# A change to a kernel

A Trainium2 kernel in raw Bass. Each change is traced through the code before it is run; then its result is given, and at the end why.

## The kernel

This version passes the check below. Parts that the changes do not touch are left out, as marked.

~~~python
from contextlib import ExitStack
import concourse.bass as bass
from concourse import mybir
F32 = mybir.dt.float32
F16 = mybir.dt.float16
BF16 = mybir.dt.bfloat16
I32 = mybir.dt.int32
ACT = mybir.ActivationFunctionType
ALU = mybir.AluOpType
AX = mybir.AxisListType
P = 128
MB = 128
EPS = 1e-5
WSCALE = 256.0
QSCALE = 16.0
MASKED = -1.0e30
TAKEN = -1.0e30
UNROLL = 4
def at(t, n=1):
    return bass.ds(t, n)
def flamingo_moe_block(nc, x, ctxT, mask, g_xattn, g_ffn, wqT, q_b, wkT, k_b, wvT, v_b, gate_w, w1, w2, out):
    B, L, D = x.shape
    LK = mask.shape[1]
    H, HD = 16, D // 16
    E, _, F = w1.shape
    NT = B * L // P
    TB = L // P
    KD = D // P
    KF = F // P
    HG = P // HD
    NG = H // HG
    RG = 4
    PW = 2 * LK
    SW = 2 * PW
    HR = H // RG
    HK = H * LK
    NC = -(-HK // P)
    TAIL = HK - (NC - 1) * P
    VW = HD + 1
    CH = 3
    head0 = [min(P * c // LK, H - CH) for c in range(NC)]
    NP = B * L * 2 // (2 * MB)
    NU = 2 * NP + E - 1
    NJ = NP + E - 1
    EP = 3
    EU = 2 * EP
# ... lines 47 to 50 left out
    RW = D + 1 + E
    TOK = slice(D, D + 1)
    WTS = slice(D + 1, RW)
    NS = 4
    CAP = B * L + MB
    DUMP = E * CAP
    GT = UNROLL
    CONSTS = 11
    WS = 2
    AHEAD = 4
    POOL_LOW = (2, 6, 10)
    PIECE = 256
    WCH = 4 * E
    LG = SW
    LO = H * VW
    xs = nc.dram_tensor("token_rows", [E * CAP + MB, RW], I32).ap()
    with ExitStack() as ctx:
        def sb(name, shape, dt):
            return ctx.enter_context(nc.sbuf_tensor(name, shape, dt))
        def ps(name, shape, dt=F32):
            return ctx.enter_context(nc.psum_tensor(name, shape, dt))
        def sem(name):
            return ctx.enter_context(nc.semaphore(name))
        X = sb("X", [P, NT, D], F32)
        W = sb("W", [P, WCH + AHEAD, 2, F], F16)
        Wf = W[:, :, :, :].rearrange("p n s f -> p (n s f)").bitcast(F32).rearrange("p (n f) -> p n f", f=F)
# ... lines 77 to 81 left out
        rows = sb("rows", [P, 2 * GT, RW], F32)
# ... lines 83 to 90 left out
        def setup_view(n, where="probT"):
            room, o = lent[where]
            lent[where][1] = o + n
            assert o + n <= room.shape[1]
            return room[:, o:o + n]
# ... lines 96 to 132 left out
        before = sb("before", [P, P], BF16)
# ... lines 134 to 186 left out
        blk_e = sb("blk_e", [1, NJ], I32)
        blk_r = sb("blk_r", [1, NU], I32)
        padrow = sb("padrow", [1, E], F32)
        padi = sb("padi", [1, E], I32)
        pT = ps("pT", [P, 512])
        pS = ps("pS", [P, 4, 512])
# ... lines 193 to 254 left out
        rstd2_done = sem("rstd2_done")
        xn2_ready = sem("xn2_ready")
        xbT_hi = sem("xbT_hi")
        held_made = sem("held_made")
# ... lines 259 to 261 left out
        logit_sb = sem("logit_sb")
        w_hi = sem("w_hi")
        w_scaled = sem("w_scaled")
        w_lo = sem("w_lo")
        w_lo_v = sem("w_lo_v")
        route_done = sem("route_done")
        gap_ready = sem("gap_ready")
        exp_ready = sem("exp_ready")
        pick_ready = sem("pick_ready")
        rank_ps = sem("rank_ps")
        rank_used = sem("rank_used")
        slots_ready = sem("slots_ready")
        rows_sent = [sem(f"rows_sent{i}") for i in range(GT)]
        zero_made = sem("zero_made")
        dump_sent = sem("dump_sent")
        final_done = sem("final_done")
        blk_ready = sem("blk_ready")
        w1_copied = sem("w1_copied")
        early_made = sem("early_made")
        early_ready = sem("early_ready")
        rows_late = sem("rows_late")
        pads_sent = sem("pads_sent")
        xbT_ps = sem("xbT_ps")
        xbT_sb = sem("xbT_sb")
        h_ps = sem("h_ps")
        h_act = sem("h_act")
        h_hi = sem("h_hi")
        h_lo = sem("h_lo")
        h_used = sem("h_used")
        y_sb = sem("y_sb")
        tokens_made = sem("tokens_made")
        share_done = sem("share_done")
        first_share = sem("first_share")
        row_meta = sem("row_meta")
        meta_done = sem("meta_done")
        w_in = [sem(f"w_in{i}") for i in range(2)]
        xb_in = [sem(f"xb_in{i}") for i in range(2)]
        y_out = [sem(f"y_out{i}") for i in range(2)]
        x1_sent = sem("x1_sent")
        def some(count):
            return not isinstance(count, int) or count > 0
        def attention_steps(eng, step):
            for s in range(NT + 2 * UNROLL):
                step(s, s % UNROLL, s // UNROLL - 2 if s >= 2 * UNROLL else None)
        def pool_makes(j):
            return 0 if j == NT - 1 else 2 if j in POOL_LOW else 1
        def by_pool(j):
            return sum(pool_makes(n) for n in range(j + 1))
        def by_vector(j):
            return 2 * (j + 1) - by_pool(j)
        def live(t):
            return not isinstance(t, int) or 0 <= t < NT
        def late(t):
            return isinstance(t, int) and t >= NT - GT
        def batch_of(eng, t):
            return t // TB if isinstance(t, int) else eng.snap(t // TB)
        block = ctx.enter_context(nc.Block())
        @block.sync
        def _(sp):
# ... lines 321 to 332 left out
            def load_expert(e):
                if some(e * 16):
                    sp.wait_ge(w_in[0], e * 16)
                sp.dma_start(Wf[:, at(e * 4 + AHEAD, 2), :], w1r[:, at(e), :, :].rearrange("p o k f -> p (o k) f")
                             ).then_inc(w_in[0], 16)
                if some(e * 16):
                    sp.wait_ge(w_in[1], e * 16)
                sp.dma_start(Wf[:, at(e * 4 + AHEAD + 2, 2), :].rearrange("p c (f d) -> p c f d", d=D),
                             w2r[:, at(e), :, :, :].rearrange("p o c f d -> p (o c) f d")).then_inc(w_in[1], 16)
            load_expert(0)
            with sp.Fori(1, E) as e:
                load_expert(e)
            outr = out[0:B * L, :].rearrange("(t p) d -> p t d", p=P)
            for t in range(NT):
                sp.wait_ge(x1_done, t + 1)
                sp.dma_start(outr[:, t, :], X[:, t, :]).then_inc(x1_sent, 16)
            r = sp.alloc_register("row")
            def load_rows(i):
                if i > 1:
                    sp.wait_ge(xbT_ps, i - 1)
                    sp.wait_ge(meta_done, 3 * (i - 1))
                for h, n in enumerate(units[i]):
                    sp.reg_load(r, blk_r[0:1, n:n + 1])
                    sp.dma_start(xb[:, i % 2, h, :].bitcast(I32), xs[at(sp.snap(r, min_val=0, max_val=DUMP), MB), :]).then_inc(xb_in[i % 2], 16)
            sp.wait_ge(early_ready, 1)
            for k in range(GT):
                sp.wait_ge(rows_sent[k], 32 * (NT // GT - 1))
            load_rows(0)
            load_rows(1)
            sp.wait_ge(blk_ready, 1)
            sp.wait_ge(dump_sent, 32)
            for e in range(E):
                if e == E // 2:
                    for i in range(2, EP):
                        load_rows(i)
                sp.reg_load(r, padi[0:1, e:e + 1])
                sp.dma_start(xs[at(sp.snap(r, min_val=0, max_val=(E - 1) * CAP + B * L), MB), :], zrows.bitcast(I32)).then_inc(pads_sent, 16)
            sp.wait_ge(pads_sent, 16 * E)
            sp.wait_ge(blk_ready, 3)
            sp.wait_ge(rows_late, 32 * GT)
            for i in range(EP, NJ):
                load_rows(i)
            sp.wait_ge(x1_sent, 16 * NT)
            for a in range(2):
                sp.wait_ge(y_out[a], sent[NJ - 1 if (NJ - 1) % 2 == a else NJ - 2])
        @block.gpsimd
        def _(pool):
            pool.memset(ident[:, :], 0.0).then_inc(const_made, 1)
            pool.memset(ident16[:, :], 0.0).then_inc(const_made, 1)
            pool.memset(neghalf[:, :], -0.5).then_inc(const_made, 1)
            pool.memset(ones[:, :], 1.0).then_inc(const_made, 1)
            pool.memset(wscale[:, :], WSCALE).then_inc(const_made, 1)
            pool.memset(before[:, :], 1.0).then_inc(const_made, 1)
            pool.memset(headm[:, :, :], 1.0).then_inc(const_made, 1)
# ... lines 387 to 420 left out
            pool.tensor_scalar(desc[:, :], iota_i[:, 1, 0:E], -1.0, float(E), ALU.mult, ALU.add).then_inc(chunk_made, 1)
            pool.tensor_scalar(eoff[:, :], iota_i[:, 1, 0:E], float(CAP), None, ALU.mult).then_inc(chunk_made, 1)
            pool.tensor_scalar(eoffd[:, :], iota_i[0:1, 1, 0:E], float(CAP), -float(DUMP), ALU.mult, ALU.add).then_inc(chunk_made, 1)
            pool.tensor_copy(estep[:, :], iota_i[0:1, 1, 0:E]).then_inc(chunk_made, 1)
            pool.tensor_copy(rstep[:, :], iota_i[0:1, 0, :]).then_inc(chunk_made, 1)
            pool.iota(tokens[:, :], pattern=[[P, NT]], base=0, channel_multiplier=1).then_inc(tokens_made, 1)
            def inverse_deviation(c):
                q = slice(c * NT // 4, (c + 1) * NT // 4)
                pool.wait_ge(mv1_done, (c + 1) * NT // 4)
                pool.tensor_scalar(ve1[:, q], mv1[:, q, 1], EPS, None, ALU.add).then_inc(ve1_done, 1)
                pool.wait_ge(ve1_done, c + 1)
                pool.tensor_tensor(rstd1[:, q], ve1[:, q], neghalf[:, q], ALU.pow).then_inc(rstd1_done, 1)
                pool.tensor_scalar(nmean1[:, q], mv1[:, q, 0], -1.0, None, ALU.mult).then_inc(nmean1_done, 1)
                pool.wait_ge(rstd1_done, c + 1)
                pool.wait_ge(nmean1_done, c + 1)
                pool.tensor_tensor(shift1[:, q], nmean1[:, q], rstd1[:, q], ALU.mult).then_inc(shift1_done, 1)
# ... lines 437 to 440 left out
                for h in range(2):
                    pool.tensor_tensor(
                        kbd[:, 1, g, h, :].rearrange("p (j k) -> p j k", j=2),
                        kTs[:, h, g, LK:2 * LK].rearrange("p (o k) -> p o k", o=1).broadcast_to([P, 2, LK]),
                        pairm[:, :, :].broadcast_to([P, 2, LK]), ALU.mult).then_inc(kbd_done, 1)
            def stand_in_rows():
                pool.wait_ge(q_ps, NT)
                pool.memset(zrows, 0.0).then_inc(zero_made, 1)
                pool.memset(upto[:, :, :], 1.0).then_inc(zero_made, 1)
                pool.wait_ge(zero_made, 2)
                pool.affine_select(out=upto[:, :, :], in_=upto[:, :, :], compare_op=ALU.is_ge, fill=0.0, base=0,
                                   pattern=[[1, E], [-1, E]], channel_multiplier=0).then_inc(zero_made, 1)
                pool.iota(zrows[:, TOK].bitcast(I32), pattern=[[0, 1]], base=B * L, channel_multiplier=1).then_inc(zero_made, 1)
            def stand_in_sent():
                pool.wait_ge(zero_made, 4)
                pool.dma_start(xs[DUMP:DUMP + MB, :], zrows.bitcast(I32)).then_inc(dump_sent, 16)
                pool.dma_start(out[B * L:B * L + P, :], zrows[:, 0:D]).then_inc(dump_sent, 16)
            def scatter(k, g, ways=(0, 1)):
                for c in ways:
                    pool.indirect_dma_start(
                        out=xs[:, :], out_offset=bass.IndirectOffsetOnAxis(ap=sloti[:, g % 2, c, k:k + 1], axis=0),
                        in_=rows[:, g % 2 * GT + k, :].bitcast(I32), in_offset=None).then_inc(rows_late if g == NT // GT - 1 else rows_sent[k], 16)
            def deviation(s, u):
                t, a = s - 3, (u + 1) % 2
                if live(t):
                    pool.wait_ge(mv2_done, t + 1)
                    if some(t - 1):
                        pool.wait_ge(xn2_ready, t - 1)
                    pool.tensor_scalar(ve2[:, a, :], mv2[:, a, 1:2], EPS, None, ALU.add).then_inc(ve2_done, 1)
                    pool.wait_ge(ve2_done, t + 1)
                    pool.tensor_tensor(rstd2[:, a, :], ve2[:, a, :], neghalf[:, 0:1], ALU.pow).then_inc(rstd2_done, 1)
            def scatter_while_last_tile(s, u, grp):
                pool.wait_ge(xn2_ready, NT - 2)
                pool.wait_ge(slots_ready, grp + 1)
                pool.wait_ge(row_meta, grp * 2 + 2)
                pool.wait_ge(held_made, grp)
                pool.tensor_tensor(held[:, :], neghalf[:, 0:1], neghalf[:, 0:1], ALU.mult).then_inc(held_made, 1)
                scatter(0, grp)
                scatter(1, grp)
                pool.wait_ge(xn2_ready, NT - 1)
                scatter(2, grp, (0,))
                deviation(s, u)
                scatter(2, grp, (1,))
                pool.wait_ge(xn2_ready, NT)
                scatter(3, grp)
            def step(s, u, grp):
                if s == NT + 1:
                    stand_in_rows()
                    stand_in_sent()
                if s == NT + 2:
                    scatter_while_last_tile(s, u, grp)
                    return
                if s >= 3 * GT and s < (NT // GT + 1) * GT and u == 0:
                    pool.wait_ge(xn2_ready, s - GT)
                    scatter(2, s // GT - 3)
                    scatter(3, s // GT - 3)
                early_group = grp is not None and grp < NT // GT - 2
                if grp is not None and u == (3 if early_group else 2):
                    pool.wait_ge(xn2_ready, min(s - GT, NT))
                    pool.wait_ge(slots_ready, grp + 1)
                    pool.wait_ge(row_meta, grp * 2 + 2)
                    if grp > 0:
                        pool.wait_ge(held_made, grp)
                    pool.tensor_tensor(held[:, :], neghalf[:, 0:1], neghalf[:, 0:1], ALU.mult).then_inc(held_made, 1)
                    scatter(0, grp)
                    scatter(1, grp)
                if grp is not None and not early_group and u == 3 and s != NT + 3:
                    pool.wait_ge(xn2_ready, min(s - GT, NT))
                    scatter(2, grp)
                    pool.wait_ge(xn2_ready, min(s - GT + 1, NT))
                    scatter(3, grp)
                if s == 1:
                    for c in range(1, 4):
                        inverse_deviation(c)
                deviation(s, u)
                j = s - WS
                if live(j) and pool_makes(j):
                    pool.wait_ge(w_scaled, j + 1)
                    for c in (1, 0)[:pool_makes(j)]:
                        for n in range(0, F, PIECE):
                            ins = pool.tensor_tensor(W[:, j * 2 + c, 1, n:n + PIECE], Wf[:, j * 2 + c + AHEAD, n:n + PIECE],
                                                     W[:, j * 2 + c, 0, n:n + PIECE], ALU.subtract)
                        ins.then_inc(w_lo, 1)
            attention_steps(pool, step)
            pool.wait_ge(x1_sent, 16 * NT)
            pool.wait_ge(dump_sent, 32)
            for i in range(NJ):
# ... lines 528 to 530 left out
                for h, n in enumerate(units[i]):
                    pool.wait_ge(y_sb, n + 1)
                    pool.indirect_dma_start(
                        out=out[:, :], out_offset=bass.IndirectOffsetOnAxis(ap=blk_tok[:, n:n + 1], axis=0),
                        in_=yb[:, i % 2, h, :], in_offset=None, compute_op=ALU.add).then_inc(y_out[i % 2], 16)
        @block.scalar
        def _(act):
# ... lines 538 to 556 left out
            def normalise(t):
                act.wait_ge(shift1_done, 1 if t < NT // 4 else 4)
                if some(t - 1):
                    act.wait_ge(xnT_ps, t - 1)
                act.activation(xn[:, t % 2, :], X[:, t, :], ACT.Identity, scale=rstd1[:, t:t + 1],
                               bias=shift1[:, t:t + 1]).then_inc(xn_ready, 1)
            normalise(0)
            def step(s, u, grp):
                def probabilities_out(t, r):
                    act.wait_ge(pt_ps, t * 3 + r + 1)
                    if r == 0:
                        if some(t):
                            act.wait_ge(o_ps, t)
                    lo_c, hi_c = 4 * r, min(4 * r + 4, NC)
                    full = hi_c if hi_c < NC else NC - 1
                    last = act.activation(probT[:, lo_c * P:full * P], pP[:, r % 2, 0:(full - lo_c) * P], ACT.Copy)
                    if hi_c == NC:
                        last = act.activation(probT[0:TAIL, full * P:NC * P],
                                              pP[0:TAIL, r % 2, (full - lo_c) * P:(NC - lo_c) * P], ACT.Copy)
                    last.then_inc(pt_sb, 1)
                def weight_high(j, c):
                    act.activation(W[:, j * 2 + c, 0, :], Wf[:, j * 2 + c + AHEAD, :],
                                   ACT.Copy, scale=WSCALE).then_inc(w_hi, 1)
                if live(s - 3):
                    probabilities_out(s - 3, 0)
# ... lines 582 to 598 left out
                if live(j):
                    act.wait_ge(w_in[j % 2], j * 8 + 16 - j % 2 * 8)
                    if j >= AHEAD // 2:
                        act.wait_ge(w_lo, by_pool(j - AHEAD // 2))
                        if by_vector(j - AHEAD // 2) > 0:
                            act.wait_ge(w_lo_v, by_vector(j - AHEAD // 2))
                    weight_high(j, 1)
                    weight_high(j, 0)
# ... lines 607 to 628 left out
                if live(j) and pool_makes(j):
                    act.wait_ge(w_hi, j * 2 + 2)
                    for c in (1, 0)[:pool_makes(j)]:
                        last = act.activation(Wf[:, j * 2 + c + AHEAD, :], Wf[:, j * 2 + c + AHEAD, :],
# ... lines 633 to 636 left out
            def gelu(i):
                for n in range(first_step[i], first_step[i + 1]):
                    act.wait_ge(h_ps, n + 1)
                    if n + 1 > NS:
                        act.wait_ge(h_lo, n + 1 - NS)
                    act.activation(hid[:, n % NS, :], hbank[n % NS][:, 0:512], ACT.Gelu_apprx_tanh,
                                   scale=1.0 / WSCALE).then_inc(h_act, 1)
            def y_copy(i):
                if i == 0:
                    act.wait_ge(rows_late, 32 * GT)
                act.wait_ge(h_used, first_step[i + 1])
                act.wait_ge(meta_done, 3 * (i + 1))
                if i > 1:
                    act.wait_ge(y_out[i % 2], sent[i - 2])
                for h, n in enumerate(units[i]):
                    act.activation(yb[:, i % 2, h, :], ybank[i % 2][:, h * D:(h + 1) * D], ACT.Copy,
                                   scale=blk_w[:, n:n + 1]).then_inc(y_sb, 1)
            def x_high(i):
                n = len(units[i]) * D
                act.wait_ge(xbT_ps, i + 1)
                if i > 1:
                    act.wait_ge(h_ps, first_step[i - 1])
                act.activation(xbT[:, i % 2, 0:n], tbank[i % 2][:, 0:n], ACT.Copy).then_inc(xbT_hi, 1)
# ... lines 660 to 669 left out
        def _(pe):
# ... lines 671 to 685 left out
            def values_spread():
                pe.wait_ge(vaug_done, B)
                pe.wait_ge(chunk_made, -(-(LK + P) // LK))
                pe.wait_ge(const_made, CONSTS)
                for c in range(NC):
                    r0 = P * c % LK
                    o = c % (NC // 2) * B * CH * VW
                    mm = pe.matmul(pP[:, c // (NC // 2), o:o + B * CH * VW].rearrange("p (b n) -> p b n", b=B),
                                   spread[0:LK, r0:r0 + P],
                                   vaug[0:LK, :, head0[c]:head0[c] + CH, :].rearrange("p b h w -> p b (h w)"),
                                   start=True, stop=True)
                mm.then_inc(vc_ps, 1)
            def step(s, u, grp):
                tp, ap = s - 3, (u + 1) % 2
                def probabilities(r):
                    if some(tp * 3 + max(r - 1, 0)):
                        pe.wait_ge(pt_sb, tp * 3 + max(r - 1, 0))
                    for c in range(4 * r, min(4 * r + 4, NC)):
                        n = P if c < NC - 1 else TAIL
                        mm = pe.transpose(pP[0:n, r % 2, (c - 4 * r) * P:(c - 4 * r + 1) * P],
                                          prob[:, ap, c * P:c * P + n], ident[:, :])
                    mm.then_inc(pt_ps, 1)
                def values(r):
                    pe.wait_ge(pt_sb, tp * 3 + r + 1)
                    for c in range(4 * r, min(4 * r + 4, NC)):
                        n = P if c < NC - 1 else TAIL
                        mm = pe.matmul(pO[:, head0[c] * VW:(head0[c] + CH) * VW], probT[0:n, c * P:(c + 1) * P],
                                       vbd[0:n, at(b), c, :].rearrange("p o n -> p (o n)"),
                                       start=(c == 0), stop=(c == NC - 1), skip_group_check=True)
                    return mm
# ... lines 716 to 723 left out
                if live(t):
                    pe.wait_ge(xn2_ready, t + 1)
                    pe.wait_ge(xnT_lo, min(s, NT) if isinstance(s, int) else s)
                    if some(NG * min(s, NT) if isinstance(s, int) else NG * s):
                        pe.wait_ge(q_lo, NG * min(s, NT) if isinstance(s, int) else NG * s)
                    for k in range(KD):
                        mm = pe.transpose(pT[:, k * P:(k + 1) * P], rows[:, r, k * P:(k + 1) * P], ident[:, :])
# ... lines 731 to 776 left out
                if grp is not None and u == 1:
                    pe.wait_ge(pick_ready, grp + 1)
                    pe.wait_ge(shift_done, 2 * min(s - 1, NT) if isinstance(s, int) else (s - 1) * 2)
                    for k in range(GT + 1):
                        for m in range(min(k, GT)):
# ... lines 782 to 809 left out
            pe.wait_ge(w_lo, by_pool(NT - 1))
            pe.wait_ge(w_lo_v, by_vector(NT - 1))
            ereg = [pe.alloc_register(f"block_expert{a}") for a in range(2)]
            expert = {}
            def load_x(i):
                w = len(units[i]) * P
                pe.wait_ge(xb_in[i % 2], sent[i])
                if i > 1:
                    pe.wait_ge(xbT_sb, i - 1)
                for h in range(len(units[i])):
                    for k in range(KD):
                        mm = pe.transpose(tbank[i % 2][:, k * w + h * P:k * w + (h + 1) * P],
                                          xb[:, i % 2, h, k * P:(k + 1) * P], ident[:, :])
                mm.then_inc(xbT_ps, 1)
            def expert_of(i):
                if i == EP:
                    pe.wait_ge(blk_ready, 3)
                pe.reg_load(ereg[i % 2], blk_e[0:1, i:i + 1])
                return pe.snap(ereg[i % 2], min_val=0, max_val=E - 1)
# ... lines 829 to 878 left out
        def _(dve):
            def statistics(c):
                dve.wait_ge(x_in[c], 16)
                for t in range(c * NT // 4, (c + 1) * NT // 4):
                    dve.bn_stats(stat1[:, t, :], X[:, t, :]).then_inc(stat1_done, 1)
                for t in range(c * NT // 4, (c + 1) * NT // 4):
                    dve.wait_ge(stat1_done, t + 1)
                    dve.bn_aggr(mv1[:, t, :], stat1[:, t, :]).then_inc(mv1_done, 1)
            statistics(0)
            dve.wait_ge(kT_hi, 1)
            dve.tensor_tensor(kTs[:, 1, :, :], kTf[:, :, :], kTs[:, 0, :, :], ALU.subtract).then_inc(kT_lo, 1)
            dve.wait_ge(head_made, 2)
            dve.tensor_reduce(pairm[:, :, 0], headm[:, :, 0].rearrange("p (r j) -> p j r", j=2), AX.X, ALU.add).then_inc(pair_made, 1)
            dve.wait_ge(wq_hi, 1)
            dve.scalar_tensor_tensor(out=wqs[:, 1, :, :], in0=wq[:, :, :], scalar=QSCALE, in1=wqs[:, 0, :, :],
                                     op0=ALU.mult, op1=ALU.subtract).then_inc(wq_lo, 1)
            dve.wait_ge(v_ps, 1)
            dve.wait_ge(const_made, CONSTS)
# ... lines 897 to 899 left out
            dve.wait_ge(tanh_done, 1)
            dve.tensor_scalar(gffn[:, :], gains[:, 3:4], 1.0 / WSCALE, None, ALU.mult).then_inc(final_done, 1)
            dve.wait_ge(final_done, 1)
            dve.wait_ge(qb_done, 1)
            SELECT = 11
            SHARE = 14
            ROUTE = 20
            def wide(v):
                return v.rearrange("p (t o) -> p t o", o=1).broadcast_to([P, GT, E])
            def select_experts(g, t0):
                R, V = rt, rv
                base = g * ROUTE
                n = 0
                def done(ins):
                    nonlocal n
                    n += 1
                    ins.then_inc(route_done, 1)
                def after():
                    dve.wait_ge(route_done, base + n)
# ... lines 919 to 945 left out
                if g > 0:
                    dve.wait_ge(exp_ready, g)
                dve.tensor_tensor(V["gap"][:, :], V["m2"][:, :], V["m1"][:, :], ALU.subtract).then_inc(gap_ready, 1)
                yield
                done(dve.tensor_tensor(R["eq"][:, :, :], R["rest"][:, :, :], wide(V["m2"][:, :]), ALU.is_equal))
# ... lines 951 to 964 left out
            def share_out(g, t0, n):
                R, V = rt, rv
                base = g * ROUTE
                def done(ins):
                    nonlocal n
                    n += 1
                    ins.then_inc(route_done, 1)
                def after():
                    dve.wait_ge(route_done, base + n)
                oh1 = chosen[:, 0, at(t0, GT), :]
                oh2 = chosen[:, 1, at(t0, GT), :]
                dve.wait_ge(exp_ready, g + 1)
                done(dve.tensor_scalar(V["ws"][:, :], V["odds"][:, :], 1.0, None, ALU.add))
                yield
                after()
                done(dve.reciprocal(V["rws"][:, :], V["ws"][:, :]))
                yield
                after()
                dve.tensor_scalar(comb[:, 0, :], V["rws"][:, :], gffn[:, 0:1], None, ALU.mult).then_inc(first_share, 1)
                yield
                done(dve.scalar_tensor_tensor(out=comb[:, 1, :], in0=V["odds"][:, :], scalar=gffn[:, 0:1],
# ... lines 986 to 993 left out
            def read_ranks(g, t0, n):
                R = rt
                dve.wait_ge(rank_ps, g + 1)
                dve.wait_ge(s_ps, min(t0 + 2 * UNROLL + 1, NT))
                dve.tensor_tensor(R["rank"][:, :, :], pR[:, 0:GT * E].rearrange("p (t e) -> p t e", t=GT),
                                  count[:, :].rearrange("p (o e) -> p o e", o=1).broadcast_to([P, GT, E]), ALU.add).then_inc(route_done, 1)
                yield
                dve.wait_ge(route_done, g * ROUTE + n + 1)
                dve.tensor_tensor(count[:, :], pR[:, GT * E:(GT + 1) * E], count[:, :], ALU.add).then_inc(rank_used, 1)
                yield
            def give_slots(g, t0):
                R = rt
# ... lines 1006 to 1009 left out
                def done(ins):
                    nonlocal n
                    n += 1
                    ins.then_inc(route_done, 1)
                def after():
                    dve.wait_ge(route_done, base + n)
# ... lines 1016 to 1029 left out
                yield
                rec = rows[:, g % 2 * GT:(g % 2 + 1) * GT, :]
                dve.wait_ge(share_done, g * 2 + 2)
                dve.wait_ge(tokens_made, 1)
                dve.tensor_copy(rec[:, :, TOK].bitcast(I32), tokens[:, at(t0, GT)].rearrange("p (t o) -> p t o", o=1)).then_inc(row_meta, 1)
                yield
                dve.tensor_tensor(rec[:, :, WTS], R["w1"][:, :, :], R["w2"][:, :, :], ALU.add).then_inc(row_meta, 1)
                yield
                after()
                dve.tensor_scalar(sloti[:, g % 2, :, :], slot[:, :, :], 0.0, None, ALU.add).then_inc(slots_ready, 1)
                yield
                assert n == ROUTE, n
            def block_diagonal_keys():
                dve.wait_ge(kT_lo, 1)
                dve.wait_ge(pair_made, 1)
                for g in range(NG):
                    for h in range(2):
                        dve.tensor_tensor(
                            kbd[:, 0, g, h, :].rearrange("p (j k) -> p j k", j=2),
                            kTs[:, h, g, 0:LK].rearrange("p (o k) -> p o k", o=1).broadcast_to([P, 2, LK]),
                            pairm[:, :, :].broadcast_to([P, 2, LK]), ALU.mult).then_inc(kbd_done, 1)
                dve.wait_ge(mask_in, 16)
                dve.tensor_scalar(maskrow[:, :, 0, :], maski[:, :, :],
                                  0.0, MASKED, ALU.is_gt, ALU.mult).then_inc(mask_done, 1)
            def block_diagonal_values():
                dve.wait_ge(vc_ps, 1)
                dve.wait_ge(chunk_made, -(-(LK + P) // LK) + 2 * NC + 10)
                for b in range(B):
                    for n in range(2):
                        hc = NC // 2
                        src = pP[:, n, 0:hc * B * CH * VW].rearrange("p (c b h w) -> p b c h w", b=B, c=hc, h=CH)
                        dve.tensor_tensor(vbd[:, b, n * hc:(n + 1) * hc, :].rearrange("p c (h w) -> p c h w", h=CH),
                                          src[:, b, :, :, :],
                                          chunkm[:, n * hc:(n + 1) * hc, :].rearrange("p c (h o) -> p c h o", o=1).broadcast_to(
                                              [P, hc, CH, VW]), ALU.mult).then_inc(vbd_done, 1)
            SPREAD = NT // GT - 2
            now = iter(())
            def route():
                next(now, None)
            def route_all():
                for _ in now:
                    pass
            def share_and_slots(g, t0):
                if g < SPREAD:
                    yield from read_ranks(g, t0, SELECT)
                    yield from share_out(g, t0, SELECT + 1)
                else:
                    yield from share_out(g, t0, SELECT)
                    yield from read_ranks(g, t0, SHARE)
                yield from give_slots(g, t0)
            def step(s, u, grp):
                nonlocal now
                if grp is not None and grp < SPREAD and u == 2:
                    now = share_and_slots(grp, grp * GT)
                t, a = s - 2, u % 2
                if live(t):
                    dve.wait_ge(s_ps, t + 1)
                    scores = pS[:, :, 0:SW].rearrange("p r (h k) -> p r h k", h=HR)
                    shifted = prob[:, a, :].rearrange("p (r h k) -> p r h k", r=RG, h=HR)
                    peak = mx[:, a, :].rearrange("p (r h) -> p r h", r=RG)
                    dve.tensor_reduce(peak, scores, AX.X, ALU.max).then_inc(max_done, 2)
                    route()
                    dve.wait_ge(max_done, t * 2 + 2)
                    if some(t * 3 - 3):
                        dve.wait_ge(pt_ps, t * 3 - 3)
                    def shift(r0):
                        dve.tensor_tensor(shifted[:, r0:r0 + 2, :, :], scores[:, r0:r0 + 2, :, :],
                                          peak[:, r0:r0 + 2, :].rearrange("p r (h o) -> p r h o", o=1).broadcast_to([P, 2, HR, LK]),
                                          ALU.subtract).then_inc(shift_done, 1)
                    shift(0)
                    route()
                t, a = s, u % 2
                if live(t):
                    dve.wait_ge(xnT_hi, t + 1)
                    dve.tensor_tensor(xnT[:, a, 1, :, :], pT[:, 0:KD * P].rearrange("p (k n) -> p k n", k=KD),
                                      xnT[:, a, 0, :, :], ALU.subtract).then_inc(xnT_lo, 1)
                    route()
                if s == 1:
                    statistics(2)
                t, a = s - 2, u % 2
                if live(t):
                    shift(2)
                    route()
                t, a, r = s - 4, u % 2, (s - 4) % (2 * GT)
                if live(t):
                    dve.wait_ge(rstd2_done, t + 1)
                    if t >= 2 * GT:
                        dve.wait_ge(xn2T_ps, t - 2 * GT + 1)
                        dve.wait_ge(rows_sent[t % GT], 32 * (t // GT - 1))
                    dve.tensor_scalar(rows[:, r, 0:D], X[:, at(t), :].rearrange("p o d -> p (o d)"), mv2[:, a, 0:1],
                                      rstd2[:, a, :], ALU.subtract, ALU.mult).then_inc(xn2_ready, 1)
                    route()
                t, a = s - 3, (u + 1) % 2
                if live(t):
                    dve.wait_ge(o_ps, t + 1)
                    heads = pO[:, 0:H * VW].rearrange("p (h w) -> p h w", h=H)
                    dve.reciprocal(rsum[:, a, :], heads[:, :, HD]).then_inc(rsum_done, 1)
                    route()
                    dve.wait_ge(rsum_done, t + 1)
                    dve.tensor_tensor(att[:, :].rearrange("p (h w) -> p h w", h=H), heads[:, :, 0:HD],
                                      rsum[:, a, :].rearrange("p (h o) -> p h o", o=1).broadcast_to([P, H, HD]),
                                      ALU.mult).then_inc(att_done, 1)
                    route()
                    dve.wait_ge(att_done, t + 1)
                    dve.wait_ge(xn_ready, t + 1)
                    xt = X[:, at(t), :].rearrange("p o d -> p (o d)")
                    dve.scalar_tensor_tensor(out=xt, in0=att[:, :], scalar=gains[:, 2:3], in1=xt,
                                             op0=ALU.mult, op1=ALU.add).then_inc(x1_done, 1)
                    route()
                    n = dve.snap(t + 1)
                    dve.wait_ge(const_made, CONSTS)
                    dve.wait_ge(x1_done, n)
                    dve.bn_stats(stat2[:, a, :], xt).then_inc(stat2_done, 1)
                    route()
                    n = dve.snap(t + 1)
                    dve.wait_ge(const_made, CONSTS)
                    dve.wait_ge(stat2_done, n)
                    dve.bn_aggr(mv2[:, a, :], stat2[:, a, :]).then_inc(mv2_done, 1)
                    route()
                if u == 1:
                    route_all()
                if isinstance(s, int) and s == 0:
                    block_diagonal_keys()
                t, a = s, u % 2
                if live(t):
                    dve.wait_ge(q_hi, NG * (t + 1))
                    for g in range(NG):
                        dve.scalar_tensor_tensor(out=qT[:, a, 1, g, :], in0=pQ[:, g * P:(g + 1) * P],
                                                 scalar=qb16[:, g:g + 1], in1=qT[:, a, 0, g, :],
                                                 op0=ALU.add, op1=ALU.subtract).then_inc(q_lo, 1)
                        route()
                t = s - 5
                if live(t):
                    dve.wait_ge(logit_ps, t + 1)
                    dve.tensor_copy(logit[:, t, :], pO[:, LO:LO + E]).then_inc(logit_sb, 1)
                    if grp is not None and grp < SPREAD and u == 0:
                        now = select_experts(grp, grp * GT)
                    route()
                if s == NT + 3:
                    early_table()
                if s == NT + 1:
                    now = share_and_slots(grp, grp * GT)
                    route_all()
                j = s - WS
                if live(j):
                    dve.wait_ge(w_hi, j * 2 + 2)
                    for c in (1, 0)[pool_makes(j):]:
                        dve.scalar_tensor_tensor(out=W[:, j * 2 + c, 1, :], in0=Wf[:, j * 2 + c + AHEAD, :], scalar=WSCALE,
                                                 in1=W[:, j * 2 + c, 0, :], op0=ALU.mult, op1=ALU.subtract).then_inc(w_lo_v, 1)
                        route()
                if isinstance(s, int) and s == 1:
                    block_diagonal_values()
                    statistics(3)
                if s == 0:
                    statistics(1)
                if u == 2:
                    route_all()
                if grp is not None and grp >= SPREAD and u == 0:
                    now = select_experts(grp, grp * GT)
                    route_all()
                if grp is not None and grp >= SPREAD and u == 1 and s != NT + 1:
                    now = share_and_slots(grp, grp * GT)
                    route_all()
            def by_unit(v, n):
                return v.rearrange("p (j o) -> p j o", o=1).broadcast_to([v.shape[0], n, E])
            def by_expert(v, n):
                return v.rearrange("p (o e) -> p o e", o=1).broadcast_to([v.shape[0], n, E])
            nearly = 0
            def early_table():
                X = early
                def made(ins, n=1):
                    nonlocal nearly
                    nearly += n
                    ins.then_inc(early_made, 1)
                    dve.wait_ge(early_made, nearly)
                kf = NT // 2 - 1
                dve.wait_ge(w_lo, by_pool(NT - 1))
                dve.wait_ge(w_lo_v, by_vector(NT - 1))
                dve.wait_ge(zero_made, 4)
                made(dve.tensor_tensor(over[:, :, 0:kf], count[:, :].rearrange("p (e o) -> p e o", o=1).broadcast_to([P, E, kf]),
                                       kstep[:, 2:NT].rearrange("p (o k t) -> p o k t", o=1, t=2)[:, :, :, 0].broadcast_to([P, E, kf]),
                                       ALU.is_ge))
                made(dve.tensor_reduce(X["full"][:, :], over[:, :, 0:kf], AX.X, ALU.add))
                made(dve.tensor_scalar(X["held"][:, :], X["full"][:, :], 2.0, None, ALU.mult))
                made(dve.tensor_tensor(cum[:, 0, :, :], by_expert(X["held"][:, :], E), upto[:, :, :], ALU.mult))
                made(dve.tensor_reduce(X["end"][:, :], cum[:, 0, :, :], AX.X, ALU.add))
                dve.memset(pastP[:, 0:EU, 0:1], 1.0).then_inc(early_made, 1)
                dve.tensor_tensor(X["prev"][:, :], X["end"][:, :], X["held"][:, :], ALU.subtract).then_inc(early_made, 1)
                made(dve.tensor_tensor(pastP[:, 0:EU, 1:], by_unit(jstep[:, 0:EU], EU), by_expert(X["end"][:, :], EU), ALU.is_ge), 3)
                dve.tensor_scalar(X["cap"][:, :], X["prev"][:, :], float(EU), None, ALU.min).then_inc(early_made, 1)
                dve.scalar_tensor_tensor(out=coef[:, 0, :], in0=X["prev"][0:1, :], scalar=-float(MB), in1=eoffd[:, :],
                                         op0=ALU.mult, op1=ALU.add).then_inc(early_made, 1)
                made(dve.tensor_tensor(owner[:, 0:EU, :], pastP[:, 0:EU, 0:E], pastP[:, 0:EU, 1:], ALU.subtract), 3)
                dve.scalar_tensor_tensor(out=X["units"][:, :], in0=X["end"][:, :], scalar=float(EU), in1=X["cap"][:, :],
                                         op0=ALU.min, op1=ALU.subtract).then_inc(early_made, 1)
                made(dve.tensor_tensor(rowP[:, 0:EU, :], by_unit(rstep[:, 0:EU], EU), by_expert(coef[:, 0, :], EU), ALU.add), 2)
                dve.tensor_tensor(named[:, 0:EU, :], owner[0:1, 0:EU, :], by_expert(estep[:, :], EU), ALU.mult).then_inc(early_made, 1)
                made(dve.tensor_tensor(rowP[:, 0:EU, :], rowP[:, 0:EU, :], owner[0:1, 0:EU, :], ALU.mult), 2)
                dve.tensor_reduce(uexp[:, 0:EU], named[:, 0:EU, :], AX.X, ALU.add).then_inc(early_made, 1)
                made(dve.tensor_reduce(urow[:, 0:EU], rowP[:, 0:EU, :], AX.X, ALU.add), 2)
                dve.tensor_scalar(blk_r[:, 0:EU], urow[:, 0:EU], float(DUMP), None, ALU.add).then_inc(early_ready, 1)
                dve.tensor_reduce(blk_e[:, 0:EP], uexp[:, 0:EU].rearrange("p (j o) -> p j o", o=2), AX.X, ALU.max).then_inc(early_ready, 1)
                made(dve.scalar_tensor_tensor(out=eoffx[:, :], in0=X["units"][0:1, :], scalar=float(MB), in1=eoffd[:, :],
# ... lines 1233 to 1235 left out
            def fin(ins, n=1):
                nonlocal nfin
                nfin += n
                ins.then_inc(final_done, 1)
                dve.wait_ge(final_done, nfin)
            def blkdone(ins):
                ins.then_inc(blk_ready, 1)
            def held_table():
                nonlocal nfin
                fin(dve.tensor_tensor(over[:, :, :], count[:, :].rearrange("p (e o) -> p e o", o=1).broadcast_to([P, E, NT]),
                                      kstep[:, :].rearrange("p (o k) -> p o k", o=1).broadcast_to([P, E, NT]), ALU.is_gt))
                dve.tensor_tensor(padrow[:, :], count[0:1, :], eoff[0:1, :], ALU.add).then_inc(max_done, 1)
                dve.wait_ge(max_done, 2 * NT + 1)
                blkdone(dve.tensor_copy(padi[:, :], padrow[:, :]))
                fin(dve.tensor_reduce(nblk[:, 1, :], over[:, :, :], AX.X, ALU.add), 1)
                fin(dve.tensor_reduce(nblk[:, 0, :], over[:, :, :].rearrange("p e (k o) -> p e k o", o=2)[:, :, :, 1], AX.X, ALU.add))
                dve.scalar_tensor_tensor(out=held_by[:, 0, :], in0=nblk[:, 0, :], scalar=2.0, in1=early["units"][:, :],
                                         op0=ALU.mult, op1=ALU.subtract).then_inc(final_done, 1)
                fin(dve.scalar_tensor_tensor(out=held_by[:, 1, :], in0=nblk[:, 0, :], scalar=-2.0, in1=nblk[:, 1, :],
                                             op0=ALU.mult, op1=ALU.add), 2)
                fin(dve.tensor_tensor(cum[:, :, :, :], held_by[:, :, :].rearrange("p s (o e) -> p s o e", o=1).broadcast_to([P, 2, E, E]),
                                      upto[:, :, :].rearrange("p (o e) k -> p o e k", o=1).broadcast_to([P, 2, E, E]), ALU.mult))
                fin(dve.tensor_reduce(end[:, :, :], cum[:, :, :, :], AX.X, ALU.add))
            def job_table():
# ... lines 1260 to 1266 left out
                dve.scalar_tensor_tensor(out=coef[:, 0, :], in0=end[0:1, 0, :], scalar=-float(MB), in1=coef[:, 1, :],
                                         op0=ALU.mult, op1=ALU.add).then_inc(final_done, 1)
                dve.tensor_tensor(owner[:, EU:, :], pastP[:, EU:, 0:E], pastP[:, EU:, 1:], ALU.subtract).then_inc(final_done, 1)
                fin(dve.tensor_tensor(ownerS[:, :, :], pastS[:, :, 0:E], pastS[:, :, 1:], ALU.subtract), 3)
                dve.tensor_tensor(rowP[:, EU:, :], by_unit(rstep[:, 0:NU - EU], NU - EU), by_expert(coef[:, 0, :], NU - EU), ALU.add).then_inc(final_done, 1)
                fin(dve.tensor_tensor(rowS[:, :, :], ownerS[0:1, :, :], by_expert(coef[:, 1, :], E), ALU.mult), 2)
# ... lines 1273 to 1277 left out
                fin(dve.tensor_tensor(urow[:, NU - E:], urow[:, NU - E:], srow, ALU.add), 2)
                blkdone(dve.tensor_scalar(blk_r[:, EU:], urow[:, EU:], float(DUMP), None, ALU.add))
                fin(dve.tensor_reduce(uexp[:, EU:], named[:, EU:, :], AX.X, ALU.add))
                dve.tensor_copy(blk_e[:, NP:NJ], uexp[:, 2 * NP:NU]).then_inc(final_done, 1)
# ... lines 1282 to 1284 left out
            def xb_copy(i):
                c = len(units[i])
                n, w = first_unit[i], c * P
                dve.wait_ge(xbT_hi, i + 1)
                dve.tensor_tensor(xbT[:, i % 2, KD * w:2 * KD * w], tbank[i % 2][:, 0:KD * w], xbT[:, i % 2, 0:KD * w],
                                  ALU.subtract).then_inc(xbT_sb, 1)
                rec = xb[:, i % 2, 0:c, :]
                dve.tensor_copy(blk_tok[:, n:n + c].rearrange("p (h o) -> p h o", o=1), rec[:, :, TOK].bitcast(I32)).then_inc(meta_done, 1)
                dve.tensor_tensor(weighed[:, n:n + c, :], rec[:, :, WTS], owner[:, n:n + c, :], ALU.mult).then_inc(meta_done, 1)
                dve.wait_ge(meta_done, 3 * i + 2)
                dve.tensor_reduce(blk_w[:, n:n + c], weighed[:, n:n + c, :], AX.X, ALU.add).then_inc(meta_done, 1)
            copy_reg = dve.alloc_register("copied_expert")
            def weights_copy(i):
                if i == NP:
                    dve.wait_ge(x1_sent, 16 * NT)
                dve.wait_ge(h_ps, first_step[i - 1])
                dve.reg_load(copy_reg, blk_e[0:1, i:i + 1])
                e = dve.snap(copy_reg, min_val=0, max_val=E - 1)
                dve.tensor_copy(W1s[:, i % 2, :, :, :].rearrange("p k s f -> p (k s f)"),
                                We[:, at(e), 0:KD, :, :].rearrange("p o k s f -> p (o k s f)")).then_inc(w1_copied, 1)
            def split(i):
                for s in range(first_step[i], first_step[i + 1]):
                    dve.wait_ge(h_act, s + 1)
                    if s + 1 > NS:
                        dve.wait_ge(h_used, s + 1 - NS)
                    n = s % NS
                    dve.tensor_copy(hidS[:, n, 0, :], hid[:, n, :]).then_inc(h_hi, 1)
                    dve.wait_ge(h_hi, s + 1)
                    dve.tensor_tensor(hidS[:, n, 1, :], hid[:, n, :], hidS[:, n, 0, :], ALU.subtract).then_inc(h_lo, 1)
            held_table()
            xb_copy(0)
            xb_copy(1)
            job_table()
            for i in range(NJ):
                if i > 0 and i + 1 < NJ:
                    xb_copy(i + 1)
                split(i)
                if i + 2 >= NP and i + 2 < NJ:
                    weights_copy(i + 2)
def kernel(**inputs):
    import numpy as np
    import concourse.bacc as bacc
    from concourse.bass_utils import run_bass_kernel_spmd as run
    def laid(a):
        return np.ascontiguousarray(a)
    order = np.arange(np.asarray(inputs["L0_xattn_q_b"]).size).reshape(4, 2, 2, -1).transpose(1, 0, 2, 3).reshape(-1)
    nc = bacc.Bacc("TRN2", target_bir_lowering=False, num_devices=1)
    ctx = np.asarray(inputs["ctx_1024"])
    given = {
        "x": laid(inputs["x"]),
        "ctxT": laid(ctx.reshape(-1, ctx.shape[-1]).T),
# ... lines 1336 to 1348 left out
    args = [nc.dram_tensor("in_" + n, a.shape, mybir.dt.from_np(a.dtype), kind="ExternalInput").ap()
            for n, a in given.items()]
    out = nc.dram_tensor("out_0", [given["x"][..., 0].size + P, given["x"].shape[-1]], F32, kind="ExternalOutput").ap()
# ... lines 1352 to 1355 left out
~~~

## The check

Each version is built for the chip and then run in the instruction-level simulator with its race detector on. The run must end, and the outputs must be finite and agree with the reference within bounds. A version can fail by a data race, a semaphore race, a deadlock, NaN or inf, wrong values, a read of memory that it has not written, or a refusal by the build. The simulator fills memory that was never written with NaN and refuses most reads of bytes that still belong to an earlier tile.

## Change 1, to the kernel above

~~~diff
--- before.py
+++ after.py
@@ -280,6 +280,7 @@
         early_made = sem("early_made")
         early_ready = sem("early_ready")
         rows_late = sem("rows_late")
+        rows_third = sem("rows_third")
         pads_sent = sem("pads_sent")
         xbT_ps = sem("xbT_ps")
         xbT_sb = sem("xbT_sb")
@@ -356,7 +357,8 @@
                     sp.dma_start(xb[:, i % 2, h, :].bitcast(I32), xs[at(sp.snap(r, min_val=0, max_val=DUMP), MB), :]).then_inc(xb_in[i % 2], 16)
             sp.wait_ge(early_ready, 1)
             for k in range(GT):
-                sp.wait_ge(rows_sent[k], 32 * (NT // GT - 1))
+                sp.wait_ge(rows_sent[k], 32 * (NT // GT - 2))
+            sp.wait_ge(rows_third, 32 * GT)
             load_rows(0)
             load_rows(1)
             sp.wait_ge(blk_ready, 1)
@@ -459,7 +461,8 @@
                 for c in ways:
                     pool.indirect_dma_start(
                         out=xs[:, :], out_offset=bass.IndirectOffsetOnAxis(ap=sloti[:, g % 2, c, k:k + 1], axis=0),
-                        in_=rows[:, g % 2 * GT + k, :].bitcast(I32), in_offset=None).then_inc(rows_late if g == NT // GT - 1 else rows_sent[k], 16)
+                        in_=rows[:, g % 2 * GT + k, :].bitcast(I32), in_offset=None).then_inc(
+                            rows_late if g == NT // GT - 1 else rows_third if g == NT // GT - 2 else rows_sent[k], 16)
             def deviation(s, u):
                 t, a = s - 3, (u + 1) % 2
                 if live(t):
@@ -477,11 +480,9 @@
                 pool.tensor_tensor(held[:, :], neghalf[:, 0:1], neghalf[:, 0:1], ALU.mult).then_inc(held_made, 1)
                 scatter(0, grp)
                 scatter(1, grp)
-                pool.wait_ge(xn2_ready, NT - 1)
                 scatter(2, grp, (0,))
                 deviation(s, u)
                 scatter(2, grp, (1,))
-                pool.wait_ge(xn2_ready, NT)
                 scatter(3, grp)
             def step(s, u, grp):
                 if s == NT + 1:
@@ -1066,6 +1067,12 @@
             now = iter(())
             def route():
                 next(now, None)
+            def weight_low(j):
+                dve.wait_ge(w_hi, j * 2 + 2)
+                for c in (1, 0)[pool_makes(j):]:
+                    dve.scalar_tensor_tensor(out=W[:, j * 2 + c, 1, :], in0=Wf[:, j * 2 + c + AHEAD, :], scalar=WSCALE,
+                                             in1=W[:, j * 2 + c, 0, :], op0=ALU.mult, op1=ALU.subtract).then_inc(w_lo_v, 1)
+                    route()
             def route_all():
                 for _ in now:
                     pass
@@ -1170,13 +1177,8 @@
                 if s == NT + 1:
                     now = share_and_slots(grp, grp * GT)
                     route_all()
-                j = s - WS
-                if live(j):
-                    dve.wait_ge(w_hi, j * 2 + 2)
-                    for c in (1, 0)[pool_makes(j):]:
-                        dve.scalar_tensor_tensor(out=W[:, j * 2 + c, 1, :], in0=Wf[:, j * 2 + c + AHEAD, :], scalar=WSCALE,
-                                                 in1=W[:, j * 2 + c, 0, :], op0=ALU.mult, op1=ALU.subtract).then_inc(w_lo_v, 1)
-                        route()
+                if live(s - WS) and s != NT - 1 + WS:
+                    weight_low(s - WS)
                 if isinstance(s, int) and s == 1:
                     block_diagonal_values()
                     statistics(3)
@@ -1204,7 +1206,7 @@
                     dve.wait_ge(early_made, nearly)
                 kf = NT // 2 - 1
                 dve.wait_ge(w_lo, by_pool(NT - 1))
-                dve.wait_ge(w_lo_v, by_vector(NT - 1))
+                dve.wait_ge(w_lo_v, by_vector(NT - 2))
                 dve.wait_ge(zero_made, 4)
                 made(dve.tensor_tensor(over[:, :, 0:kf], count[:, :].rearrange("p (e o) -> p e o", o=1).broadcast_to([P, E, kf]),
                                        kstep[:, 2:NT].rearrange("p (o k t) -> p o k t", o=1, t=2)[:, :, :, 0].broadcast_to([P, E, kf]),
@@ -1311,6 +1313,7 @@
                     dve.tensor_copy(hidS[:, n, 0, :], hid[:, n, :]).then_inc(h_hi, 1)
                     dve.wait_ge(h_hi, s + 1)
                     dve.tensor_tensor(hidS[:, n, 1, :], hid[:, n, :], hidS[:, n, 0, :], ALU.subtract).then_inc(h_lo, 1)
+            weight_low(NT - 1)
             held_table()
             xb_copy(0)
             xb_copy(1)
~~~

### Trace

1. The diff, hunk by hunk:
- New semaphore `rows_third`.
- SP now waits `rows_sent[k] >= 32*(NT//GT-2)` and `rows_third >= 32*GT` before `load_rows(0)`.
- `scatter` sends group `NT//GT-2` to `rows_third`. The `rows` and `sloti` slots stay the same.
- `scatter_while_last_tile` loses the waits `xn2_ready >= NT-1` and `>= NT`.
- New DVE helper `weight_low(j)` holds the former inline body: it reads `Wf[:, j*2+c+AHEAD]` and `W[..., 0, :]`, writes `W[..., 1, :]` and increments `w_lo_v`.
- `step` calls it for every live j except at s = NT-1+WS.
- `early_table` waits `by_vector(NT-2)` in place of `by_vector(NT-1)`.
- `weight_low(NT - 1)` comes after the attention steps, before `held_table()`.

2. Sizes. `W` has `WCH + AHEAD` chunks with `WCH = 4*E`, and the steps fill 2*NT of them. Two load chunks hold w1, so KD = 2. Reading NT = 16 and E = 8 fits `POOL_LOW = (2, 6, 10)` and the name "third"; the shapes themselves are not printed. Then s runs 0..23, groups are 0..3, and grp = s//4 - 2.

3. Does every scatter reach the counter that is waited for?
- Group 0: k = 0,1 at s = 11; k = 2,3 at s = 12.
- Group 1: k = 0,1 at s = 15; k = 2,3 at s = 16.
- Group 2: all k at s = 18, in `scatter_while_last_tile`. Step s = 19 is barred by `s != NT + 3`.
- Group 3: k = 0,1 at s = 22; k = 2,3 at s = 23.

Each k has two ways of 16. `rows_sent[k]` ends at 64 = 32*(4-2). `rows_third` gets 4*2*16 = 128 = 32*GT, and `rows_late` also gets 128. All SP thresholds are exact totals. The two halves of `scatter(2, grp, ...)` add 16 each, so neither is counted twice.

4. Does another waiter need the third 32 in `rows_sent`? DVE has `dve.wait_ge(rows_sent[t % GT], 32 * (t // GT - 1))`. For t = 8..11 it asks 32, and for t = 12..15 it asks 64. Groups 0 and 1 supply those. Part of `give_slots` is left out, but reuse of a two-slot buffer by group 3 concerns group 1, whose completion is 64.

5. Can different increments now meet a wait? In the old code group 2 incremented `rows_sent[2]` and `[3]`, so DVE's waits of 64 at t = 14 and 15 had to precede them. That is what the removed `xn2_ready` waits enforced. Group 2 no longer touches `rows_sent`. Group 1's increments stay behind `xn2_ready >= 11` at s = 15 and `>= 12` at s = 16, after DVE's waits of 32 for the k concerned. `rows_third` has one threshold, the full total, so early completions of several DMAs cannot satisfy it. The Trainium skill's DMA page warns about shared counters at intermediate values; none of `rows_third` is waited for here.

6. Do the earlier scatters read finished rows? Group 2 reads `rows[:, 0..3]`, filled at t = 8..11. The kept `xn2_ready >= 14` covers them. `slots_ready >= 3` and `row_meta >= 6` cover indices and metadata. Tiles 12..15 write slots 4..7, disjoint from these reads. There is no t = 16, so slots 0..3 are not rewritten by this loop.

7. Did the removed waits protect `rstd2`? `deviation(18, 2)` handles t = 15, a = 1, with its own `xn2_ready >= 14` and `mv2_done >= 16`. The last reader of slot 1, t = 13, is covered by 14. At s = 22 Pool waits `xn2_ready >= 16` again. Closed.

8. Can this hang? DVE at s = 18 makes t = 14's rows and then `mv2_done` for t = 15. Pool then makes `rstd2` for t = 15, which DVE needs at s = 19. Fewer Pool waits add no cycle. SP waits for `rows_third` only after issuing the `out` transfers, and group 2's scatters do not depend on SP's later work.

9. The low-part counts. `by_pool(14)` = 15 + 3 = 18 and `by_vector(14)` = 30 - 18 = 12. `pool_makes(15)` = 0, so `by_pool(15)` = 18 and `by_vector(15)` = 14. DVE at s = 2 makes j = 0, c = 0; at s = 4, j = 2 nothing; at s = 16, j = 14, c = 0, giving 12. At s = 17 it now skips. `early_table` at s = 19 waits 12, which is already issued. With 14 kept it would have hung on its own later work; the changed line avoids that.

10. Does anyone need 14 before the late call? ACT waits `by_vector(j - 2)`, at most `by_vector(13)` = 11. PE waits `by_vector(NT - 1)` = 14 before the expert matmuls. DVE reaches `weight_low(15)` after s = 23; it needs only `w_hi >= 32`. Nothing in the printed attention loop waits for PE's expert phase, so no cycle. The PE wait still covers both halves of chunks 30 and 31.

11. Names and loops. `weight_low` is a closure over `route` and `now`. At the end `now` is an exhausted iterator and `next(now, None)` returns None. The instruction and its operands are unchanged, legal SBUF to SBUF.

12. Does j = 15's staging data survive until the late call? It sits in chunks 15*2+c+4 = 34 and 35 of `Wf`, beyond the 32 finished chunks, and must now live through `early_table`. No later attention tile stages there: j = 14 uses 32 and 33. The remaining danger is an alias. The old waits on `w_lo` and `w_lo_v` suggest that the early scratch, or `xb` which SP fills after `early_ready`, borrows the tail. The declarations of `over`, `cum`, `pastP` and `xb` are left out. If they lie in chunks 32 and 33, the wait of 12 plus `w_lo >= 18` is precisely enough. If any lies in 34 or 35, the weights would be overwritten. No printed line places them there.

13. Does `held_table` directly after `weight_low(15)` endanger it? Only as a write after a read on DVE. The Trainium skill's VectorE page says a next op that is held does not start until the pipe empties, and warns that this does not make a read after write safe. No printed line of `held_table` names `W`. PE, the cross-engine reader, waits for 14.

14. Do `xb`'s consumers move ahead wrongly? PE's `load_x` stays behind its waits of 18 and 14 on the low parts, so `xbT`, `hid` and the FFN buffers are not written earlier than the late weight pass by that chain. SP's `load_rows(0)` and `(1)` can run ahead of it; that is harmless unless `xb` is in the alias case of step 12. `y_copy` still follows `rows_late >= 128`, and reaches group 2's completion through SP, `xb_in` and PE.

15. Weighing. Counters, slot reuse and progress all close on printed lines. The riskiest new access is the late read of `Wf` chunks 34 and 35; the staging index `j*2+c+AHEAD` and the wait `by_vector(NT - 2)` separate it from chunks 32 and 33, with hidden placement as the residual doubt. A failure would most likely be a race or wrong values there. The forecast is a pass.

Verdict before the run: it passes the check (chance of passing: 66 in 100).

### Result

The version passed the check. It also gave the right result on a Trainium2 chip.

## Why change 1 passed

A near version failed with a semaphore race:

~~~text
SemaphoreRace: Pool (I-914) increments semaphore 178:rows_sent2 from 64 to 80 and is not ordered after DVE (I-11987)'s wait for it >= 64, which can be met by Pool (I-861) (incremented it to 48), Pool (I-864) (incremented it to 64) and also by Pool (I-864) (incremented it to 64) and this update: on hardware the wait may pass after either.
~~~

From that version to this one:

~~~diff
--- before.py
+++ after.py
@@ -281,4 +281,5 @@
         early_ready = sem("early_ready")
         rows_late = sem("rows_late")
+        rows_third = sem("rows_third")
         pads_sent = sem("pads_sent")
         xbT_ps = sem("xbT_ps")
@@ -357,5 +358,6 @@
             sp.wait_ge(early_ready, 1)
             for k in range(GT):
-                sp.wait_ge(rows_sent[k], 32 * (NT // GT - 1))
+                sp.wait_ge(rows_sent[k], 32 * (NT // GT - 2))
+            sp.wait_ge(rows_third, 32 * GT)
             load_rows(0)
             load_rows(1)
@@ -460,5 +462,6 @@
                     pool.indirect_dma_start(
                         out=xs[:, :], out_offset=bass.IndirectOffsetOnAxis(ap=sloti[:, g % 2, c, k:k + 1], axis=0),
-                        in_=rows[:, g % 2 * GT + k, :].bitcast(I32), in_offset=None).then_inc(rows_late if g == NT // GT - 1 else rows_sent[k], 16)
+                        in_=rows[:, g % 2 * GT + k, :].bitcast(I32), in_offset=None).then_inc(
+                            rows_late if g == NT // GT - 1 else rows_third if g == NT // GT - 2 else rows_sent[k], 16)
             def deviation(s, u):
                 t, a = s - 3, (u + 1) % 2
~~~

The place most likely to break was reuse of `rows` slot 6. Tile 14 overwrites it after `dve.wait_ge(rows_sent[t % GT], 32 * (t // GT - 1))`, which is `rows_sent[2] >= 64`. That must mean both ways of group 0 and of group 1 have landed, since group 1's `scatter(2, ...)` reads the same slot. The change removes Pool's `xn2_ready` waits for `NT - 1` and `NT`, which had kept group 2's increments of `rows_sent[2]` and `rows_sent[3]` behind DVE's waits.

The near version has those waits removed but still counts group 2 on `rows_sent[k]`. Its message names this: Pool I-914 takes `rows_sent2` from 64 to 80, while DVE I-11987 waits for 64, meant to be met by I-861 and I-864. I-914 is ordered neither after that wait nor after I-861's increment, so it could stand in for part of I-861's count. Here `rows_third if g == NT // GT - 2` moves group 2 off that counter. `rows_sent[k]` ends at 64, and SP waits for exactly 64 on each plus `rows_third` at 128, the full total.

The deciding rule comes from the message: an increment that is not among those a wait is meant to count, but could help to meet it, must be ordered after that wait or after the increments that the wait is meant to count. The Trainium skill's DMA page gives the hardware ground: DMAs in flight on one semaphore can fill each other's count. The near version on a chip: not run.

The trace in hindsight. The forecast was right. Step 5 decided it: it tied the removed `xn2_ready` waits to the DVE waits of 64 at tiles 14 and 15, and saw that group 2 no longer counts there. Steps 3 and 4 supply the totals 64, 128 and 128, which recount correctly.

Step 2 inferred NT = 16 and E = 8; the message's 64 on `rows_sent2` fits NT = 16. Step 12 rested on left-out declarations for scratch placed near `Wf` chunks 34 and 35, and step 15 ranked that first. The simulator pass and the correct chip result settle that doubt for this version, though no printed line shows the placement. Steps 9 and 10 recount: 12 for `early_table`, 14 for PE, at most 11 for ACT.

To carry over. When a Pool-side wait is removed ahead of DMA scatters, list every semaphore those scatters increment and every other engine's intermediate wait on it. Every increment beyond those such a wait is meant to count must be ordered after that wait or after the increments it is meant to count; failing that, a separate counter for the later DMAs, awaited only at its full total, is a cure.
